# A change to a kernel

A Trainium2 kernel in raw Bass. Each change is traced through the code before it is run; then its result is given, and at the end why.

## The inputs

From the reference program:

~~~python
kernel_name = 'mk_seq_postln_d1_jaxref_r8_4c2d12'
_drawn_inputs = setup_inputs
def setup_inputs(seed: int=0):
    np.random.seed(seed)
    _w = jnp.asarray
    def _L0_attn_setup():
        import jax, jax.numpy as jnp
        import numpy as np
        HEADS = 4
        DIM_HEAD = 32
        EPS = 1e-05
        key = jax.random.key(seed)
        ks = jax.random.split(key, 6)
        b, n, dim = (8, 512, 128)
        hidden = HEADS * DIM_HEAD
        x = jax.random.normal(ks[0], (b, n, dim), dtype=jnp.float32)
        gamma = jnp.ones((1, 1, dim), dtype=jnp.float32)
        beta = jnp.zeros((1, 1, dim), dtype=jnp.float32)
        w_qkv = jax.random.normal(ks[1], (dim, hidden * 3), dtype=jnp.float32) / np.sqrt(dim)
        w_out = jax.random.normal(ks[2], (hidden, dim), dtype=jnp.float32) / np.sqrt(hidden)
        b_out = jnp.zeros((dim,), dtype=jnp.float32)
        return {'x': x, 'gamma': gamma, 'beta': beta, 'w_qkv': w_qkv, 'w_out': w_out, 'b_out': b_out}
    _L0_attn_in = _L0_attn_setup()
    def _L0_ffn_setup():
        import jax, jax.numpy as jnp
        import numpy as np
        B, S, D, H, E, K = (2, 256, 128, 256, 8, 2)
        key = jax.random.key(seed)
        ks = jax.random.split(key, 9)
        sc_d = 1.0 / np.sqrt(D)
        sc_h = 1.0 / np.sqrt(H)
        return {'x': jax.random.normal(ks[0], (B, S, D), dtype=jnp.float32), 'w_router': jax.random.normal(ks[1], (E, D), dtype=jnp.float32) * sc_d, 'Wg': jax.random.normal(ks[2], (E, H, D), dtype=jnp.float32) * sc_d, 'Wu': jax.random.normal(ks[3], (E, H, D), dtype=jnp.float32) * sc_d, 'Wd': jax.random.normal(ks[4], (E, D, H), dtype=jnp.float32) * sc_h, 'sg': jax.random.normal(ks[5], (H, D), dtype=jnp.float32) * sc_d, 'su': jax.random.normal(ks[6], (H, D), dtype=jnp.float32) * sc_d, 'sd': jax.random.normal(ks[7], (D, H), dtype=jnp.float32) * sc_h}
    _L0_ffn_in = _L0_ffn_setup()
    _d = {'L0_attn_x': _L0_attn_in['x'], 'L0_attn_gamma': _L0_attn_in['gamma'], 'L0_attn_beta': _L0_attn_in['beta'], 'L0_attn_w_qkv': _L0_attn_in['w_qkv'], 'L0_attn_w_out': _L0_attn_in['w_out'], 'L0_attn_b_out': _L0_attn_in['b_out'], 'L0_ffn_w_router': _L0_ffn_in['w_router'], 'L0_ffn_Wg': _L0_ffn_in['Wg'], 'L0_ffn_Wu': _L0_ffn_in['Wu'], 'L0_ffn_Wd': _L0_ffn_in['Wd'], 'L0_ffn_sg': _L0_ffn_in['sg'], 'L0_ffn_su': _L0_ffn_in['su'], 'L0_ffn_sd': _L0_ffn_in['sd']}
    _x0 = _d['L0_attn_x']
    _d['L0_attn_x'] = jax.random.normal(jax.random.fold_in(jax.random.key(seed), 1), (8, 512, 128), dtype=_x0.dtype)
    del _x0
    return _d
def setup_inputs(seed=0):
    import zlib
    import numpy as np
    out = dict(_drawn_inputs(seed))
    spreads = {'L0_attn_gamma': (1.0, 0.2), 'L0_attn_beta': (0.0, 0.1), 'L0_attn_b_out': (0.0, 0.1)}
    factors = {}
    for name, (base, spread) in spreads.items():
        noise = np.random.default_rng([zlib.crc32(name.encode()), seed]).standard_normal(out[name].shape)
        drawn = base * np.exp(spread * noise) if base else spread * noise
        out[name] = jnp.asarray(drawn.astype(out[name].dtype))
    for name, factor in factors.items():
        out[name] = (out[name] * factor).astype(out[name].dtype)
    return out
~~~

## The kernel

This version passes the check below. Parts that the changes do not touch are left out, as marked.

~~~python
import concourse.bass as bass
from concourse import mybir
from contextlib import ExitStack
class Tile:
    def __init__(self, t, parity):
        self.t, self.p = t, parity
    def next(self):
        return Tile(self.t + 1, 1 - self.p)
    def prev(self):
        return Tile(self.t - 1, 1 - self.p)
def build(nc, x_d, small_d, bout_d, experts_d, out_d):
    F32, F32R, U32 = mybir.dt.float32, mybir.dt.float32r, mybir.dt.uint32
    ALU = mybir.AluOpType
    ACT = mybir.ActivationFunctionType
    AX = mybir.AxisListType
    B, N, D = x_d.shape
    P = 128
    C = N // P
    NX = experts_d.shape[0]
    E = NX - 1
    H = (experts_d.shape[2]) // 3
    HH = H // P
    NH = NX * HH
    NG = E * HH
    HEADS, DH = 4, 32
    EPS = 1e-5
    LAST = B - 1
    R = 3
    LAG = 3
    WD = 2 * H
    ctx = ExitStack()
    with ctx:
        def sb(name, shape, dt=F32):
            return ctx.enter_context(nc.sbuf_tensor(name, shape, dt))
        def sem(name):
            return ctx.enter_context(nc.semaphore(name))
# ... lines 37 to 40 left out
        wk, wv, wout, wqT = (small[:, i * P:(i + 1) * P] for i in range(4))
        router_raw = small[:, 4 * P:4 * P + E]
        gamma = small[:, 4 * P + E:4 * P + E + 1]
        beta = small[:, 4 * P + E + 1:4 * P + E + 2]
# ... lines 45 to 49 left out
        neg_half = sb("neg_half", [P, C])
# ... lines 51 to 56 left out
        xhat = sb("xhat", [P, C, D])
        xnT = sb("xnT", [P, N])
        expT = sb("expT", [P, N])
        kneg = sb("kneg", [P, 1])
        ksum = sb("ksum", [P, 1])
        kinv = sb("kinv", [P, 1])
        probT = sb("probT", [P, N])
        prob = sb("prob", [P, C, P])
        av = sb("av", [P, P])
# ... lines 66 to 103 left out
        def bank(name):
            return ctx.enter_context(nc.psum_tensor(name, [P, N], F32))
        ps_g = [bank(f"ps_g{i}") for i in range(R)]
        ps_u = [bank(f"ps_u{i}") for i in range(R)]
        ps_y = bank("ps_y")
        ps_a = bank("ps_a")
        comb_dram = nc.dram_tensor("comb_dram", [B, C, E, P], F32, kind="Internal").ap()
        x_loaded = [sem(f"x_loaded{b}") for b in range(B)]
        small_loaded, bout_loaded = sem("small_loaded"), sem("bout_loaded")
        w_loaded = [sem(f"w_loaded{i}") for i in range(NX)]
        w_hi_done, w_lo_dve, w_lo_pool = sem("w_hi_done"), sem("w_lo_dve"), sem("w_lo_pool")
        router_hi_done, router_lo_done = sem("router_hi_done"), sem("router_lo_done")
        ident_zero, consts_done, mask_done = sem("ident_zero"), sem("consts_done"), sem("mask_done")
        mask_zero = sem("mask_zero")
        stats_all_done, mv_all_done = sem("stats_all_done"), sem("mv_all_done")
        vareps_all_done, rstd_all_done = sem("vareps_all_done"), sem("rstd_all_done")
        xhat_done, xhatT_done, xn_done = sem("xhat_done"), sem("xhatT_done"), sem("xn_done")
        k_done, kmax_done, exp_done = sem("k_done"), sem("kmax_done"), sem("exp_done")
        kinv_done, probT_done, probt_done = sem("kinv_done"), sem("probT_done"), sem("probt_done")
        prob_done, av_done, av_copied = sem("prob_done"), sem("av_done"), sem("av_copied")
        ctx_done, ctxm_done = sem("ctx_done"), sem("ctxm_done")
        ctxo_done, ctxo_copied = sem("ctxo_done"), sem("ctxo_copied")
# ... lines 126 to 134 left out
        topi_done, chosen_done, chosen_w_done = sem("topi_done"), sem("chosen_done"), sem("chosen_w_done")
        comb_done, combT_done, combT_copied = sem("comb_done"), sem("combT_done"), sem("combT_copied")
        comb_stored = sem("comb_stored")
        gate_loaded = [sem(f"gate_loaded{e}") for e in range(E)]
# ... lines 139 to 142 left out
        stats2_done, mv2_done = sem("stats2_done"), sem("mv2_done")
        vareps2_done, rstd2_done = sem("vareps2_done"), sem("rstd2_done")
        out_ready, out_stored = sem("out_ready"), sem("out_stored")
        class Slots:
            XT, K, Y, PROB, AV, CTX, CTXO, MIX, ATT, X1T, ROUTE, COMB = 0, 1, 4, 5, 6, 7, 8, 9, 10, 14, 15, 17
        class FirstSlots(Slots):
            COMB0, XT, K = 1, 2, 3
            PROB, AV, CTX, CTXO, MIX, ATT, X1T, ROUTE, COMB = 6, 7, 8, 9, 10, 11, 14, 15, 17
        SPLITS_DVE, SPLITS_POOL = [0, 1, 6, 7, 8], [2, 3, 4, 5]
        def bcast(ap, shape):
            return ap.to_broadcast(shape)
        waited = {e: sem(f"waited_{n}") for e, n in ((nc.vector, "dve"), (nc.gpsimd, "pool"), (nc.sync, "sp"))}
        def wait_apart(eng, semaphore, value):
            eng.wait_ge(semaphore, value)
            if not isinstance(value, int):
                eng.sem_inc(waited[eng], 1)
        block = ctx.enter_context(nc.Block())
        def steps(eng, step):
            step(Tile(0, 0), True, False)
            with eng.Fori(0, (B - 2) // 2) as i:
                step(Tile(i * 2 + 1, 1), False, False)
                step(Tile(i * 2 + 2, 0), False, False)
            step(Tile(LAST, LAST % 2), False, True)
        @block.sync
        def _(sp):
            x_view = x_d.rearrange("b (c p) d -> b p c d", p=P)
            def load_x(b):
                sp.dma_start(x_all[:, b, :, :], x_view[b]).then_inc(x_loaded[b], 16)
            def load_expert(e):
                sp.dma_start(w_raw[:, e, :], experts_d[e]).then_inc(w_loaded[e], 16)
# ... lines 173 to 181 left out
            def spread_gates(a):
                wait_apart(sp, combT_copied, a.t + 1)
                sp.dma_start(comb_dram[a.t].rearrange("c e n -> (c e) n"), combT[:, :]).then_inc(comb_stored, 16)
                wait_apart(sp, comb_stored, a.t * 16 + 16)
                for e in range(E):
                    if not (isinstance(a.t, int) and a.t == 0):
                        sp.wait_ge(gated_done, (a.t - 1) * NG + HH * (e + 1))
                    sp.dma_start(gate[:, e, :].rearrange("p (c n) -> p c n", c=C),
                                 comb_dram[a.t, :, e, :].partition_broadcast(P))\
                      .then_inc(gate_loaded[e], 16)
            def store(t):
                wait_apart(sp, out_ready, t.t + 1)
                sp.dma_start(out_d.rearrange("b (c p) d -> b p c d", p=P)[t.t], out_sb[:, :, :])\
                  .then_inc(out_stored, 16)
            def step(t, first, last):
                if first:
                    spread_gates(t)
                else:
                    store(t.prev())
                if not last:
                    spread_gates(t.next())
            steps(sp, step)
            store(Tile(LAST, 0))
            sp.wait_ge(out_stored, 16 * B)
        @block.gpsimd
        def _(pool):
            pool.memset(ident[:, :], 0.0).then_inc(ident_zero, 1)
            pool.memset(neg_half[:, :], -0.5)
            pool.memset(euler[:, :], 2.718281828459045)
            pool.iota(iota[:, :], pattern=[[1, E]], base=0, channel_multiplier=0)
            pool.wait_ge(ident_zero, 1)
            pool.affine_select(out=ident[:, :], in_=ident[:, :], compare_op=ALU.not_equal, fill=1.0,
                               base=0, pattern=[[-1, P]], channel_multiplier=1).then_inc(consts_done, 1)
            pool.wait_ge(consts_done, 1)
            def inverse_root(out, var, tmp, var_ready, n, tmp_done, done):
                wait_apart(pool, var_ready, n)
                pool.tensor_scalar(tmp, var, EPS, None, ALU.add).then_inc(tmp_done, 1)
                pool.wait_ge(tmp_done, n)
                pool.tensor_tensor(out, tmp, neg_half[:, :], ALU.pow).then_inc(done, 1)
            def twice_x(a):
                if isinstance(a.t, int) and a.t < 2:
                    pool.wait_ge(x_loaded[a.t], 16)
                    pool.wait_ge(bout_loaded, 16)
                if not (isinstance(a.t, int) and a.t == 0):
                    wait_apart(pool, res_done, a.t)
                pool.tensor_tensor(x_plus[:, :, :], x_all[:, a.t, :, :],
                                   bout[:, None, :].to_broadcast([P, C, D]), ALU.add).then_inc(x_plus_done, 1)
                wait_apart(pool, x_plus_done, a.t + 1)
                pool.tensor_tensor(x_twice[:, :, :], x_plus[:, :, :], x_all[:, a.t, :, :], ALU.add)\
                    .then_inc(x_twice_done, 1)
            def norm_x(b):
                inverse_root(rstd_all[:, b, :], mv_all[:, b, :, 1], vareps_all[:, b, :],
                             mv_all_done, b + 1, vareps_all_done, rstd_all_done)
            def split_weights(e):
                pool.wait_ge(w_hi_done, e + 1)
                pool.tensor_tensor(w_lo[:, e, :], w_raw[:, e, :], w_hi[:, e, :].bitcast(F32), ALU.subtract)\
                    .then_inc(w_lo_pool, 1)
            def norm1(a):
                inverse_root(rstd[:, :], mv[:, :, 1], vareps[:, :], mv_done, a.t + 1, vareps_done, rstd_done)
            def gap_power(a):
                pool.wait_ge(gap_done, a.t + 1)
                pool.tensor_tensor(gap_exp[:, :], euler[:, :], gap[:, :], ALU.pow).then_inc(gap_exp_done, 1)
            def norm2(t):
                inverse_root(rstd2[:, :], mv2[:, :, 1], vareps2[:, :], mv2_done, t.t + 1, vareps2_done, rstd2_done)
            norm_x(0)
            twice_x(Tile(0, 0))
            norm_x(1)
            for e in SPLITS_POOL:
                split_weights(e)
            norm1(Tile(0, 0))
            gap_power(Tile(0, 0))
            def gate_half(t, j):
                e = j // HH - 1
                n = t.t * NH + j
                if j % HH == 0:
                    pool.wait_ge(gate_loaded[e], t.t * 16 + 16)
                pool.wait_ge(hid_done, n + 1)
                if not (isinstance(n, int) and n < R):
                    pool.wait_ge(h_lo_done, n - R + 1)
                pool.tensor_tensor(gated[j % R][:, :], hid[j % R][:, :], gate[:, e, :], ALU.mult)\
                    .then_inc(gated_done, 1)
            def step(t, first, last):
                a = None if last else t.next()
                S = FirstSlots if first else Slots
                for j in range(NH):
                    if j >= HH:
                        gate_half(t, j)
                    if first:
                        if j >= 3 and j % 2 and j // 2 + 1 < B:
                            norm_x(j // 2 + 1)
                    if not last:
                        if j == 1:
                            twice_x(a)
                        if j == S.ATT + 2:
                            norm1(a)
                        if j == S.ROUTE:
                            gap_power(a)
                    if not first and j == S.Y + 4:
                        norm2(t.prev())
            steps(pool, step)
            norm2(Tile(LAST, 0))
        @block.scalar
        def _(act):
            act.wait_ge(small_loaded, 16)
            act.activation(router[:, 0:E], router_raw, ACT.Copy).then_inc(router_hi_done, 1)
            def split_weights(e):
                act.wait_ge(w_loaded[e], 16)
                act.activation(w_hi[:, e, :], w_raw[:, e, :], ACT.Copy).then_inc(w_hi_done, 1)
            def norm_out(a):
                act.wait_ge(xhatT_done, a.t + 1)
                act.activation(xnT[:, :], ps_a[:, :], ACT.Identity, bias=beta, scale=gamma)\
                   .then_inc(xn_done, 1)
            def exps(a):
                act.wait_ge(kmax_done, a.t + 1)
                act.activation(expT[:, :], ps_a[:, :], ACT.Exp, bias=kneg[:, :], accum_out=ksum[:, :])\
                   .then_inc(exp_done, 1)
            def copy(a, dst, src, ready, done):
                act.wait_ge(ready, a.t + 1)
                act.activation(dst, src, ACT.Copy).then_inc(done, 1)
            def copy_prob(a):
                copy(a, prob[:, :, :].rearrange("p c d -> p (c d)"), ps_a[:, :], probt_done, prob_done)
            def copy_ctxo(a):
                copy(a, ctxo[:, :], ps_a[:, 0:D], ctxo_done, ctxo_copied)
            def copy_mix(a):
                copy(a, mix[:, :], ps_a[:, 0:D], mix_done, mix_copied)
            def x1_high(a):
                copy(a, x1_hi[a.p][:, :], ps_a[:, :], x1T_done, x1_hi_done)
            def copy_combT(a):
                if not (isinstance(a.t, int) and a.t == 0):
                    act.wait_ge(comb_stored, a.t * 16)
                copy(a, combT[:, :], ps_a[0:C * E, 0:P], combT_done, combT_copied)
            def copy_y(t):
                act.wait_ge(down_done, t.t * NH + NH)
                act.activation(yT[:, :], ps_y[:, :], ACT.Copy).then_inc(y_copied, 1)
            zero = Tile(0, 0)
            norm_out(zero)
            split_weights(0)
            exps(zero)
            split_weights(1)
            split_weights(2)
            copy_prob(zero)
            split_weights(3)
            split_weights(4)
            split_weights(5)
            split_weights(6)
            copy_ctxo(zero)
            copy_mix(zero)
            split_weights(7)
            split_weights(8)
            x1_high(zero)
            def silu(t, j):
                n = t.t * NH + j
                act.wait_ge(g_done, n + 1)
                if not (isinstance(n, int) and n < R):
                    act.wait_ge(hid_done, n - R + 1)
                act.activation(act_g[j % R][:, :], ps_g[j % R][:, :], ACT.Silu).then_inc(silu_done, 1)
            def high(t, j):
                n = t.t * NH + j
                if j < HH:
                    act.wait_ge(hid_done, n + 1)
                else:
                    act.wait_ge(gated_done, t.t * NG + j - HH + 1)
                if not (isinstance(n, int) and n < R):
                    act.wait_ge(down_done, n - R + 1)
                act.activation(h_hi[j % R][:, :], gated[j % R][:, :], ACT.Copy).then_inc(h_hi_done, 1)
            def step(t, first, last):
                a = None if last else t.next()
                S = FirstSlots if first else Slots
                for j in range(NH):
                    if not first and j == LAG:
                        copy_y(t.prev())
                    if first and j == S.COMB0 + 1:
                        copy_combT(t)
                    if not last:
                        if j == S.XT + 1:
                            norm_out(a)
                        if j == S.PROB + 1:
                            copy_prob(a)
                        if j == S.CTXO + 1:
                            copy_ctxo(a)
                        if j == S.MIX + 1:
                            copy_mix(a)
                        if j == S.X1T + 1:
                            x1_high(a)
                    silu(t, j)
                    if j > 0:
                        high(t, j - 1)
                    elif not first:
                        high(t.prev(), NH - 1)
                    if not last and j == S.K + 1:
                        exps(a)
                if not last:
                    copy_combT(a)
# ... lines 375 to 378 left out
        def _(dve):
            dve.memset(head_mask[:, :], 0.0).then_inc(mask_zero, 1)
            dve.wait_ge(mask_zero, 1)
            for h in range(HEADS):
                s = slice(h * DH, (h + 1) * DH)
                last = dve.memset(head_mask[s, s], DH ** -0.5)
            last.then_inc(mask_done, 1)
            def chunk_stats(x, st, ready, value, st_done):
                dve.wait_ge(ready, value)
                for c in range(C):
                    last = dve.bn_stats(st[:, c, :], x[:, c, :])
                last.then_inc(st_done, 1)
            def chunk_means(st, m, n, st_done, m_done):
                wait_apart(dve, st_done, n)
                for c in range(C):
                    last = dve.bn_aggr(m[:, c, :], st[:, c, :])
                last.then_inc(m_done, 1)
            def normalise(a):
                dve.wait_ge(rstd_all_done, a.t + 1 if isinstance(a.t, int) and a.t < 2 else B)
                for c in range(C):
                    dve.tensor_scalar(xhat[:, c, :], x_all[:, a.t, c, :], mv_all[:, a.t, c, 0:1],
                                      rstd_all[:, a.t, c:c + 1], ALU.subtract, ALU.mult).then_inc(xhat_done, 1)
            def key_max(a):
                dve.wait_ge(k_done, a.t + 1)
                dve.tensor_reduce(kneg[:, :], ps_a[:, :], AX.X, ALU.max, negate=True).then_inc(kmax_done, 1)
            def probabilities(a):
                dve.wait_ge(exp_done, a.t + 1)
                dve.reciprocal(kinv[:, :], ksum[:, :]).then_inc(kinv_done, 1)
                dve.wait_ge(kinv_done, a.t + 1)
                dve.tensor_scalar(probT[:, :], expT[:, :], kinv[:, :], None, ALU.mult).then_inc(probT_done, 1)
            def copy_av(a):
                dve.wait_ge(av_done, a.t + 1)
                dve.tensor_scalar(av[:, :], ps_a[:, 0:P], gamma, beta, ALU.mult, ALU.add)\
                   .then_inc(av_copied, 1)
            def mask_heads(a):
                dve.wait_ge(ctx_done, a.t + 1)
                dve.tensor_tensor(ctxm[:, :], ps_a[:, 0:P], head_mask[:, :], ALU.mult).then_inc(ctxm_done, 1)
            def residual(a):
                dve.wait_ge(attn_done, a.t + 1)
                dve.wait_ge(x_twice_done, a.t + 1)
                dve.tensor_tensor(res[:, :, :].rearrange("p c d -> p (c d)"), ps_a[:, :],
                                  x_twice[:, :, :].rearrange("p c d -> p (c d)"), ALU.add).then_inc(res_done, 1)
            def first_stats(a):
                chunk_stats(res, stats, res_done, a.t + 1, stats_done)
            def first_means(a):
                chunk_means(stats, mv, a.t + 1, stats_done, mv_done)
            def first_norm(a):
                dve.wait_ge(rstd_done, a.t + 1)
                for c in range(C):
                    dve.tensor_scalar(x1[a.p][:, c, :], res[:, c, :], mv[:, c, 0:1], rstd[:, c:c + 1],
                                      ALU.subtract, ALU.mult).then_inc(x1_done, 1)
            def x1_low(a):
                dve.wait_ge(x1_hi_done, a.t + 1)
                dve.tensor_tensor(x1_lo[a.p][:, :], ps_a[:, :], x1_hi[a.p][:, :].bitcast(F32), ALU.subtract)\
                   .then_inc(x1_lo_done, 1)
            def best_two(a):
                dve.wait_ge(logits_done, a.t + 1)
                parts = ps_a[:, 0:C * 2 * E].rearrange("p (c two e) -> p c two e", c=C, two=2)
                dve.tensor_copy(logits_lo[:, :, :], parts[:, :, 1, :]).then_inc(logits_lo_copied, 1)
                dve.wait_ge(logits_lo_copied, a.t + 1)
                dve.tensor_tensor(logits[:, :, :], parts[:, :, 0, :], logits_lo[:, :, :], ALU.add)\
                   .then_inc(logits_copied, 1)
                wait_apart(dve, logits_copied, a.t + 1)
                for c in range(C):
                    last = dve.max(top[:, c, :], logits[:, c, :])
                last.then_inc(top_done, 1)
                dve.wait_ge(top_done, a.t + 1)
                dve.tensor_tensor(gap[:, :], top[:, :, 1], top[:, :, 0], ALU.subtract).then_inc(gap_done, 1)
            def mark_two(a):
                for c in range(C):
                    last = dve.max_index(topi[:, c, :], top[:, c, :], logits[:, c, :])
                last.then_inc(topi_done, 1)
                dve.wait_ge(topi_done, a.t + 1)
                dve.tensor_tensor(chosen[:, :, :, :], iota[:, None, None, :].to_broadcast([P, C, 2, E]),
                                  topi[:, :, 0:2, None].to_broadcast([P, C, 2, E]), ALU.is_equal)\
                   .then_inc(chosen_done, 1)
            def combine_weights(a):
                dve.wait_ge(gap_exp_done, a.t + 1)
                dve.tensor_scalar(den[:, :], gap_exp[:, :], 1.0, None, ALU.add).then_inc(den_done, 1)
                dve.wait_ge(den_done, a.t + 1)
                dve.reciprocal(weights[:, :, 0], den[:, :]).then_inc(w0_done, 1)
# ... lines 460 to 470 left out
            def last_residual(t):
                dve.wait_ge(y_turned, t.t + 1)
                dve.tensor_tensor(res2[:, :, :].rearrange("p c d -> p (c d)"), ps_a[:, :],
                                  x1[t.p][:, :, :].rearrange("p c d -> p (c d)"), ALU.add).then_inc(res2_done, 1)
            def last_stats(t):
                chunk_stats(res2, stats2, res2_done, t.t + 1, stats2_done)
            def last_means(t):
                chunk_means(stats2, mv2, t.t + 1, stats2_done, mv2_done)
            def last_norm(t):
                dve.wait_ge(rstd2_done, t.t + 1)
                if not (isinstance(t.t, int) and t.t == 0):
                    dve.wait_ge(out_stored, t.t * 16)
                for c in range(C):
                    last = dve.tensor_scalar(out_sb[:, c, :], res2[:, c, :], mv2[:, c, 0:1], rstd2[:, c:c + 1],
                                             ALU.subtract, ALU.mult)
                last.then_inc(out_ready, 1)
            def split_weights(e):
                dve.wait_ge(w_hi_done, e + 1)
                dve.tensor_tensor(w_lo[:, e, :], w_raw[:, e, :], w_hi[:, e, :].bitcast(F32), ALU.subtract)\
                   .then_inc(w_lo_dve, 1)
            def stats_x(b):
                chunk_stats(x_all[:, b, :, :], stats_all[:, b, :, :], x_loaded[b], 16, stats_all_done)
                chunk_means(stats_all[:, b, :, :], mv_all[:, b, :, :], b + 1, stats_all_done, mv_all_done)
            zero = Tile(0, 0)
            stats_x(0)
            dve.wait_ge(router_hi_done, 1)
            dve.tensor_tensor(router[:, E:], router_raw, router[:, 0:E].bitcast(F32), ALU.subtract)\
               .then_inc(router_lo_done, 1)
            normalise(zero)
            stats_x(1)
            split_weights(0)
            key_max(zero)
            probabilities(zero)
            split_weights(1)
            copy_av(zero)
            mask_heads(zero)
            split_weights(6)
            residual(zero)
            first_stats(zero)
            first_means(zero)
            split_weights(7)
            first_norm(zero)
            x1_low(zero)
            split_weights(8)
            best_two(zero)
            mark_two(zero)
            def product(t, j):
                n = t.t * NH + j
                dve.wait_ge(silu_done, n + 1)
                dve.wait_ge(u_done, n + 1)
                if not (isinstance(n, int) and n < R):
                    dve.wait_ge(h_lo_done, n - R + 1)
                dst = gated if j < HH else hid
                dve.tensor_tensor(dst[j % R][:, :], ps_u[j % R][:, :], act_g[j % R][:, :], ALU.mult)\
                   .then_inc(hid_done, 1)
            def low(t, j):
                n = t.t * NH + j
                dve.wait_ge(h_hi_done, n + 1)
                dve.tensor_tensor(h_lo[j % R][:, :], gated[j % R][:, :], h_hi[j % R][:, :].bitcast(F32),
                                  ALU.subtract).then_inc(h_lo_done, 1)
            def step(t, first, last):
                a = None if last else t.next()
                S = FirstSlots if first else Slots
                for j in range(NH):
                    if first:
                        if j == S.COMB0:
                            combine_weights(t)
                    elif j == S.Y + 1:
                        last_residual(t.prev())
                    if not last:
                        if j == S.XT:
                            normalise(a)
                        if j == S.K + 1:
                            key_max(a)
                        if j == S.K + 3:
                            probabilities(a)
                        if j == S.AV + 1:
                            copy_av(a)
                        if j == S.CTX + 1:
                            mask_heads(a)
                        if j == S.ATT + 1:
                            residual(a)
                        if j == S.ATT + 2:
                            first_stats(a)
                        if j == S.X1T:
                            first_norm(a)
                        if j == S.X1T + 1:
                            x1_low(a)
                        if j == S.ROUTE + 1:
                            best_two(a)
                        if j == S.COMB:
                            combine_weights(a)
                    if j >= 2:
                        low(t, j - 2)
                    elif not first:
                        low(t.prev(), NH - 2 + j)
                    product(t, j)
                    if not last:
                        if j == S.ATT + 2:
                            first_means(a)
                        if j == S.ROUTE + 1:
                            mark_two(a)
                    if first:
                        if j >= 2 and j % 2 == 0 and j // 2 + 1 < B:
                            stats_x(j // 2 + 1)
                    else:
                        if j == S.Y + 2:
                            last_stats(t.prev())
                        if j == S.Y + 3:
                            last_means(t.prev())
                        if j == S.Y + 6:
                            last_norm(t.prev())
            steps(dve, step)
            low(Tile(LAST, 1), NH - 2)
            low(Tile(LAST, 1), NH - 1)
            last_residual(Tile(LAST, 1))
            last_stats(Tile(LAST, 1))
            last_means(Tile(LAST, 1))
            last_norm(Tile(LAST, 1))
        @block.tensor
        def _(pe):
            def turn(dst, src, ready=None, count=0):
                for c in range(C):
                    if ready:
                        pe.wait_ge(ready, count + c + 1)
                    last = pe.transpose(dst[:, c * P:(c + 1) * P], src(c), ident[:, :])
                return last
            def turn_x(a):
                if not (isinstance(a.t, int) and a.t == 0):
                    pe.wait_ge(combT_copied, a.t)
                turn(ps_a, lambda c: xhat[:, c, :], xhat_done, a.t * C).then_inc(xhatT_done, 1)
            def keys(a):
                pe.wait_ge(xn_done, a.t + 1)
                pe.matmul(ps_a[:, :], wk, xnT[:, :], start=True, stop=True).then_inc(k_done, 1)
            def turn_prob(a):
                pe.wait_ge(probT_done, a.t + 1)
                if not (isinstance(a.t, int) and a.t < 2):
                    pe.wait_ge(res2_done, a.t - 1)
                turn(ps_a, lambda c: probT[:, c * P:(c + 1) * P]).then_inc(probt_done, 1)
            def weigh_x(a):
                pe.wait_ge(prob_done, a.t + 1)
                for c in range(C):
                    last = pe.matmul(ps_a[:, 0:P], xhat[:, c, :], prob[:, c, :], start=c == 0, stop=c == C - 1)
                last.then_inc(av_done, 1)
            def context(a):
                pe.wait_ge(av_copied, a.t + 1)
                pe.matmul(ps_a[:, 0:P], wv, av[:, :], start=True, stop=True).then_inc(ctx_done, 1)
            def context_out(a):
                pe.wait_ge(ctxm_done, a.t + 1)
                pe.matmul(ps_a[:, 0:D], ctxm[:, :], wout, start=True, stop=True).then_inc(ctxo_done, 1)
            def mix_queries(a):
                pe.wait_ge(ctxo_copied, a.t + 1)
                pe.matmul(ps_a[:, 0:D], wqT, ctxo[:, :], start=True, stop=True).then_inc(mix_done, 1)
            def attend(a):
                pe.wait_ge(mix_copied, a.t + 1)
                for c in range(C):
                    last = pe.matmul(ps_a[:, c * D:(c + 1) * D], xnT[:, c * P:(c + 1) * P], mix[:, :],
                                     start=True, stop=True)
                last.then_inc(attn_done, 1)
            def turn_x1(a):
                turn(ps_a, lambda c: x1[a.p][:, c, :], x1_done, a.t * C).then_inc(x1T_done, 1)
            def route(a):
                pe.wait_ge(x1_lo_done, a.t + 1)
                for c in range(C):
                    n, at = slice(c * P, (c + 1) * P), c * 2 * E
                    pe.matmul(ps_a[:, at:at + 2 * E], x1_hi[a.p][:, n], router[:, :],
                              start=True, stop=False, skip_group_check=True)
                    last = pe.matmul(ps_a[:, at:at + E], x1_lo[a.p][:, n], router[:, 0:E],
                                     start=False, stop=True, skip_group_check=True)
                last.then_inc(logits_done, 1)
            def turn_comb(a):
                pe.wait_ge(comb_done, a.t + 1)
                pe.transpose(ps_a[0:C * E, 0:P], comb[:, :, :].rearrange("p c e -> p (c e)"), ident[:, :])\
                    .then_inc(combT_done, 1)
            def turn_y(t, ready=None):
                pe.wait_ge(y_copied, t.t + 1)
                if ready:
                    pe.wait_ge(*ready)
                turn(ps_a, lambda c: yT[:, c * P:(c + 1) * P]).then_inc(y_turned, 1)
            def three(dst, e, col, hi, lo, start, stop):
                w = slice(col, col + P)
                pe.matmul(dst, w_hi[:, e, w], hi, start=start, stop=False)
                pe.matmul(dst, w_hi[:, e, w], lo, start=False, stop=False)
                return pe.matmul(dst, w_lo[:, e, w], hi, start=False, stop=stop)
            def up(t, j, first):
                e, h = j // HH, j % HH
                n = t.t * NH + j
                if j == 0:
                    pe.wait_ge(x1_lo_done, t.t + 1)
                if first and h == 0:
                    if e in SPLITS_DVE:
                        pe.wait_ge(w_lo_dve, SPLITS_DVE.index(e) + 1)
                    else:
                        pe.wait_ge(w_lo_pool, SPLITS_POOL.index(e) + 1)
                free = not (isinstance(n, int) and n < R)
                if free:
                    pe.wait_ge(silu_done, n - R + 1)
                three(ps_g[j % R][:, :], e, h * P, x1_hi[t.p][:, :], x1_lo[t.p][:, :], True, True)\
                    .then_inc(g_done, 1)
                if free:
                    pe.wait_ge(hid_done, n - R + 1)
                three(ps_u[j % R][:, :], e, H + h * P, x1_hi[t.p][:, :], x1_lo[t.p][:, :], True, True)\
                    .then_inc(u_done, 1)
            def down(t, j):
                e, h = j // HH, j % HH
                pe.wait_ge(h_lo_done, t.t * NH + j + 1)
                if j == 0 and not (isinstance(t.t, int) and t.t == 0):
                    pe.wait_ge(y_copied, t.t)
                three(ps_y[:, :], e, WD + h * P, h_hi[j % R][:, :], h_lo[j % R][:, :], j == 0, j == NH - 1)\
                    .then_inc(down_done, 1)
            def keep_clock(n):
                for _ in range(n):
                    pe.matmul(ps_y[:, 0:P], ident[:, :], ident[:, :], start=True, stop=True)
            zero = Tile(0, 0)
            pe.wait_ge(consts_done, 1)
            keep_clock(12)
            turn_x(zero)
            pe.wait_ge(small_loaded, 16)
            keep_clock(3)
            keys(zero)
            keep_clock(9)
            turn_prob(zero)
            keep_clock(3)
            weigh_x(zero)
            keep_clock(3)
            context(zero)
            keep_clock(2)
            context_out(zero)
            keep_clock(3)
            mix_queries(zero)
            keep_clock(3)
            attend(zero)
            keep_clock(14)
            turn_x1(zero)
            keep_clock(4)
            pe.wait_ge(router_lo_done, 1)
            route(zero)
            def step(t, first, last):
                a = None if last else t.next()
                S = FirstSlots if first else Slots
                for j in range(NH):
                    up(t, j, first)
                    if j == LAG + 1:
                        down(t, 0)
                    if j > LAG:
                        down(t, j - LAG)
                    elif j < LAG and not first:
                        down(t.prev(), NH - LAG + j)
                    if first:
                        if j == S.COMB0:
                            turn_comb(t)
                    if not first and j == S.Y:
                        turn_y(t.prev(), None if last else (exp_done, a.t + 1))
                    if not last:
                        if j == S.XT:
                            turn_x(a)
                        if j == S.K:
                            keys(a)
                        if j == S.PROB:
                            turn_prob(a)
                        if j == S.AV:
                            weigh_x(a)
                        if j == S.CTX:
                            context(a)
                        if j == S.CTXO:
                            context_out(a)
                        if j == S.MIX:
                            mix_queries(a)
                        if j == S.ATT:
                            attend(a)
                        if j == S.X1T:
                            turn_x1(a)
                        if j == S.ROUTE:
                            route(a)
                        if j == S.COMB:
                            turn_comb(a)
# ... lines 747 to 751 left out
def kernel(**inputs):
# ... lines 753 to 757 left out
    D = a["L0_attn_x"].shape[2]
    hidden = a["L0_attn_w_qkv"].shape[1] // 3
    w = a["L0_attn_w_qkv"]
    def up(m):
        return np.swapaxes(m, -1, -2)
    def down(m):
        m = np.swapaxes(m, -1, -2)
        m = m.reshape(*m.shape[:-2], m.shape[-2] // 128, 128, D)
        m = np.swapaxes(m, -3, -2)
        return m.reshape(*m.shape[:-2], -1)
# ... lines 768 to 779 left out
    args = [nc.dram_tensor(k, v.shape, mb.dt.from_np(v.dtype), kind="ExternalInput").ap()
            for k, v in arrays.items()]
    out = nc.dram_tensor("out", a["L0_attn_x"].shape, mb.dt.float32, kind="ExternalOutput").ap()
# ... lines 783 to 786 left out
~~~

## The check

Each version is built for the chip and then run in the instruction-level simulator with its race detector on. The run must end, and the outputs must be finite and agree with the reference within bounds. A version can fail by a data race, a semaphore race, a deadlock, NaN or inf, wrong values, a read of memory that it has not written, or a refusal by the build. The simulator fills memory that was never written with NaN and refuses most reads of bytes that still belong to an earlier tile.

## Change 1, to the kernel above

~~~diff
--- before.py
+++ after.py
@@ -107,6 +107,7 @@
         ps_u = [bank(f"ps_u{i}") for i in range(R)]
         ps_y = bank("ps_y")
         ps_a = bank("ps_a")
+        spare = ps_u[R - 1]
         comb_dram = nc.dram_tensor("comb_dram", [B, C, E, P], F32, kind="Internal").ap()
         x_loaded = [sem(f"x_loaded{b}") for b in range(B)]
         small_loaded, bout_loaded = sem("small_loaded"), sem("bout_loaded")
@@ -146,8 +147,8 @@
         class Slots:
             XT, K, Y, PROB, AV, CTX, CTXO, MIX, ATT, X1T, ROUTE, COMB = 0, 1, 4, 5, 6, 7, 8, 9, 10, 14, 15, 17
         class FirstSlots(Slots):
-            COMB0, XT, K = 1, 2, 3
-            PROB, AV, CTX, CTXO, MIX, ATT, X1T, ROUTE, COMB = 6, 7, 8, 9, 10, 11, 14, 15, 17
+            XT = K = PROB = AV = -NH
+            COMB0, CTX, CTXO, MIX, ATT, X1T, ROUTE, COMB = 1, 3, 4, 5, 6, 10, 11, 13
         SPLITS_DVE, SPLITS_POOL = [0, 1, 6, 7, 8], [2, 3, 4, 5]
         def bcast(ap, shape):
             return ap.to_broadcast(shape)
@@ -287,19 +288,19 @@
             def split_weights(e):
                 act.wait_ge(w_loaded[e], 16)
                 act.activation(w_hi[:, e, :], w_raw[:, e, :], ACT.Copy).then_inc(w_hi_done, 1)
-            def norm_out(a):
+            def norm_out(a, bank=ps_a):
                 act.wait_ge(xhatT_done, a.t + 1)
-                act.activation(xnT[:, :], ps_a[:, :], ACT.Identity, bias=beta, scale=gamma)\
+                act.activation(xnT[:, :], bank[:, :], ACT.Identity, bias=beta, scale=gamma)\
                    .then_inc(xn_done, 1)
-            def exps(a):
+            def exps(a, bank=ps_a):
                 act.wait_ge(kmax_done, a.t + 1)
-                act.activation(expT[:, :], ps_a[:, :], ACT.Exp, bias=kneg[:, :], accum_out=ksum[:, :])\
+                act.activation(expT[:, :], bank[:, :], ACT.Exp, bias=kneg[:, :], accum_out=ksum[:, :])\
                    .then_inc(exp_done, 1)
             def copy(a, dst, src, ready, done):
                 act.wait_ge(ready, a.t + 1)
                 act.activation(dst, src, ACT.Copy).then_inc(done, 1)
-            def copy_prob(a):
-                copy(a, prob[:, :, :].rearrange("p c d -> p (c d)"), ps_a[:, :], probt_done, prob_done)
+            def copy_prob(a, bank=ps_a):
+                copy(a, prob[:, :, :].rearrange("p c d -> p (c d)"), bank[:, :], probt_done, prob_done)
             def copy_ctxo(a):
                 copy(a, ctxo[:, :], ps_a[:, 0:D], ctxo_done, ctxo_copied)
             def copy_mix(a):
@@ -313,7 +314,7 @@
             def copy_y(t):
                 act.wait_ge(down_done, t.t * NH + NH)
                 act.activation(yT[:, :], ps_y[:, :], ACT.Copy).then_inc(y_copied, 1)
-            zero = Tile(0, 0)
+            zero, one = Tile(0, 0), Tile(1, 1)
             norm_out(zero)
             split_weights(0)
             exps(zero)
@@ -327,8 +328,11 @@
             copy_ctxo(zero)
             copy_mix(zero)
             split_weights(7)
+            norm_out(one, spare)
             split_weights(8)
+            exps(one, spare)
             x1_high(zero)
+            copy_prob(one, spare)
             def silu(t, j):
                 n = t.t * NH + j
                 act.wait_ge(g_done, n + 1)
@@ -398,17 +402,17 @@
                 for c in range(C):
                     dve.tensor_scalar(xhat[:, c, :], x_all[:, a.t, c, :], mv_all[:, a.t, c, 0:1],
                                       rstd_all[:, a.t, c:c + 1], ALU.subtract, ALU.mult).then_inc(xhat_done, 1)
-            def key_max(a):
+            def key_max(a, bank=ps_a):
                 dve.wait_ge(k_done, a.t + 1)
-                dve.tensor_reduce(kneg[:, :], ps_a[:, :], AX.X, ALU.max, negate=True).then_inc(kmax_done, 1)
+                dve.tensor_reduce(kneg[:, :], bank[:, :], AX.X, ALU.max, negate=True).then_inc(kmax_done, 1)
             def probabilities(a):
                 dve.wait_ge(exp_done, a.t + 1)
                 dve.reciprocal(kinv[:, :], ksum[:, :]).then_inc(kinv_done, 1)
                 dve.wait_ge(kinv_done, a.t + 1)
                 dve.tensor_scalar(probT[:, :], expT[:, :], kinv[:, :], None, ALU.mult).then_inc(probT_done, 1)
-            def copy_av(a):
+            def copy_av(a, bank=ps_a):
                 dve.wait_ge(av_done, a.t + 1)
-                dve.tensor_scalar(av[:, :], ps_a[:, 0:P], gamma, beta, ALU.mult, ALU.add)\
+                dve.tensor_scalar(av[:, :], bank[:, 0:P], gamma, beta, ALU.mult, ALU.add)\
                    .then_inc(av_copied, 1)
             def mask_heads(a):
                 dve.wait_ge(ctx_done, a.t + 1)
@@ -491,7 +495,7 @@
             def stats_x(b):
                 chunk_stats(x_all[:, b, :, :], stats_all[:, b, :, :], x_loaded[b], 16, stats_all_done)
                 chunk_means(stats_all[:, b, :, :], mv_all[:, b, :, :], b + 1, stats_all_done, mv_all_done)
-            zero = Tile(0, 0)
+            zero, one = Tile(0, 0), Tile(1, 1)
             stats_x(0)
             dve.wait_ge(router_hi_done, 1)
             dve.tensor_tensor(router[:, E:], router_raw, router[:, 0:E].bitcast(F32), ALU.subtract)\
@@ -504,16 +508,19 @@
             split_weights(1)
             copy_av(zero)
             mask_heads(zero)
+            normalise(one)
             split_weights(6)
             residual(zero)
             first_stats(zero)
             first_means(zero)
+            key_max(one, spare)
+            first_norm(zero)
+            probabilities(one)
+            x1_low(zero)
             split_weights(7)
-            first_norm(zero)
-            x1_low(zero)
-            split_weights(8)
             best_two(zero)
             mark_two(zero)
+            copy_av(one, spare)
             def product(t, j):
                 n = t.t * NH + j
                 dve.wait_ge(silu_done, n + 1)
@@ -571,6 +578,8 @@
                         if j == S.ROUTE + 1:
                             mark_two(a)
                     if first:
+                        if j == 2:
+                            split_weights(SPLITS_DVE[-1])
                         if j >= 2 and j % 2 == 0 and j // 2 + 1 < B:
                             stats_x(j // 2 + 1)
                     else:
@@ -595,22 +604,22 @@
                         pe.wait_ge(ready, count + c + 1)
                     last = pe.transpose(dst[:, c * P:(c + 1) * P], src(c), ident[:, :])
                 return last
-            def turn_x(a):
-                if not (isinstance(a.t, int) and a.t == 0):
+            def turn_x(a, bank=ps_a):
+                if not (isinstance(a.t, int) and a.t < 2):
                     pe.wait_ge(combT_copied, a.t)
-                turn(ps_a, lambda c: xhat[:, c, :], xhat_done, a.t * C).then_inc(xhatT_done, 1)
-            def keys(a):
+                turn(bank, lambda c: xhat[:, c, :], xhat_done, a.t * C).then_inc(xhatT_done, 1)
+            def keys(a, bank=ps_a):
                 pe.wait_ge(xn_done, a.t + 1)
-                pe.matmul(ps_a[:, :], wk, xnT[:, :], start=True, stop=True).then_inc(k_done, 1)
-            def turn_prob(a):
+                pe.matmul(bank[:, :], wk, xnT[:, :], start=True, stop=True).then_inc(k_done, 1)
+            def turn_prob(a, bank=ps_a):
                 pe.wait_ge(probT_done, a.t + 1)
                 if not (isinstance(a.t, int) and a.t < 2):
                     pe.wait_ge(res2_done, a.t - 1)
-                turn(ps_a, lambda c: probT[:, c * P:(c + 1) * P]).then_inc(probt_done, 1)
-            def weigh_x(a):
+                turn(bank, lambda c: probT[:, c * P:(c + 1) * P]).then_inc(probt_done, 1)
+            def weigh_x(a, bank=ps_a):
                 pe.wait_ge(prob_done, a.t + 1)
                 for c in range(C):
-                    last = pe.matmul(ps_a[:, 0:P], xhat[:, c, :], prob[:, c, :], start=c == 0, stop=c == C - 1)
+                    last = pe.matmul(bank[:, 0:P], xhat[:, c, :], prob[:, c, :], start=c == 0, stop=c == C - 1)
                 last.then_inc(av_done, 1)
             def context(a):
                 pe.wait_ge(av_copied, a.t + 1)
@@ -669,6 +678,8 @@
                     .then_inc(g_done, 1)
                 if free:
                     pe.wait_ge(hid_done, n - R + 1)
+                elif ps_u[j] is spare:
+                    pe.wait_ge(av_copied, 2)
                 three(ps_u[j % R][:, :], e, H + h * P, x1_hi[t.p][:, :], x1_lo[t.p][:, :], True, True)\
                     .then_inc(u_done, 1)
             def down(t, j):
@@ -681,7 +692,7 @@
             def keep_clock(n):
                 for _ in range(n):
                     pe.matmul(ps_y[:, 0:P], ident[:, :], ident[:, :], start=True, stop=True)
-            zero = Tile(0, 0)
+            zero, one = Tile(0, 0), Tile(1, 1)
             pe.wait_ge(consts_done, 1)
             keep_clock(12)
             turn_x(zero)
@@ -700,11 +711,16 @@
             mix_queries(zero)
             keep_clock(3)
             attend(zero)
-            keep_clock(14)
+            turn_x(one, spare)
+            keep_clock(3)
+            keys(one, spare)
+            keep_clock(6)
             turn_x1(zero)
-            keep_clock(4)
+            turn_prob(one, spare)
+            keep_clock(3)
             pe.wait_ge(router_lo_done, 1)
             route(zero)
+            weigh_x(one, spare)
             def step(t, first, last):
                 a = None if last else t.next()
                 S = FirstSlots if first else Slots
~~~

### Trace

1. Hunks in order.
 - `spare = ps_u[R - 1]` aliases `ps_u[2]`, one full bank.
 - `FirstSlots`: XT, K, PROB and AV become -18. COMB0 stays 1. CTX, CTXO, MIX, ATT, X1T, ROUTE, COMB become 3, 4, 5, 6, 10, 11, 13.
 - ACT: `norm_out`, `exps` and `copy_prob` take a `bank`, and the prologue runs them for tile 1 on `spare`.
 - DVE: `key_max` and `copy_av` take a `bank`. The prologue adds tile 1's `normalise`, `key_max`, `probabilities` and `copy_av`. `split_weights(8)` moves to j = 2 of the first step.
 - PE: four functions take a `bank`. `turn_x` skips its `combT_copied` wait for `a.t < 2`. `up` adds a wait on `av_copied` 2 before `ps_u[2]`. The prologue adds tile 1's `turn_x`, `keys`, `turn_prob` and `weigh_x`.

2. Constants: C = 4, E = 8, HH = 2, NX = 9, NH = 18, R = 3, LAG = 3. The class body reads `NH` from the enclosing function, which is legal Python. With -18, the tests j == -18, -17, -15 never hold for j in 0..17, so tile 1's front half runs once, in the prologue. Tiles 2 to 7 use `Slots` unchanged.

3. Can the prologue deadlock? PE order: `attend(0)`, `turn_x(1)`, `keys(1)`, `turn_x1(0)`, `turn_prob(1)`, `route(0)`, `weigh_x(1)`.
 - `turn_x(1)` needs `xhat_done` 5..8. `normalise(one)` sits after `mask_heads(zero)` and needs only `rstd_all_done` 2, from Pool's `norm_x(1)`.
 - `keys(1)` needs `xn_done` 2. ACT reaches `norm_out(one)` after `copy_mix(zero)` and split 7.
 - DVE `key_max(one)` needs `k_done` 2. `keys(1)` precedes `turn_x1(0)` on PE, so `first_norm(zero)` coming later on DVE makes no cycle.
 - `probabilities(one)` needs `exp_done` 2. ACT `exps(one)` comes before `x1_high(zero)`.
 - `turn_prob(1)` needs `probT_done` 2, already issued before `x1_low(zero)`. `route(0)` needs `x1_lo_done` 1, `weigh_x(1)` needs `prob_done` 2, `copy_av(one)` needs `av_done` 2. Every producer is earlier.
 - Pool's `norm1(0)` needs splits 2..5, that is `w_hi_done` up to 6, and ACT issues those before `copy_ctxo(zero)`. The chain ends.

4. Are single buffers overwritten early?
 - `xhat`: DVE passed `ctx_done` 1 in `mask_heads(zero)`, and `weigh_x(0)` precedes `context(0)` on PE. The Trainium skill (TensorE) says matmuls start and complete in program order.
 - `xnT`: rewritten after `xhatT_done` 2, which follows `attend(0)` on PE.
 - `kneg`: DVE has passed `exp_done` 1. `expT` and `ksum`: `kmax_done` 2 follows `probabilities(zero)`, whose result DVE has seen consumed through `av_done` 1.
 - `probT`: `av_done` 1 follows `turn_prob(0)`. `prob`: `probt_done` 2 follows `weigh_x(0)`. `av`: `av_done` 2 follows `context(0)`.
 All closed.

5. Is the `spare` bank safe? Transposes write it and `norm_out` reads it. `keys` waits `xn_done` 2. `key_max` reads, then `exps` after `kmax_done` 2, and `turn_prob` waits on `probT_done` 2, which follows both. `weigh_x` waits `prob_done` 2 and starts with `start=c == 0`. `copy_av` reads last. `up(0, 2)` has n = 2, so it is not free; `ps_u[2] is spare` holds and `pe.wait_ge(av_copied, 2)` precedes the write. For j = 0 and 1 the other banks are used. Closed.

6. Does moving split 8 break `w_lo_dve`? DVE order stays 0, 1, 6, 7, 8. `up` at j = 16 waits index 4 + 1 = 5, and `w_lo` of expert 8 is produced at j = 2. Closed.

7. Which wait left with tile 1's `turn_x`? Formerly it ran at j = 2 of the first step, right after `turn_comb(0)` at j = 1, and `pe.wait_ge(combT_copied, a.t)` with value 1 kept PE off `ps_a` until ACT had copied it. Now `turn_x(1)` is in the prologue on another bank, and `a.t < 2` drops the wait. What is the next `ps_a` write after `turn_comb(0)`?
 - j = 1: `pe.transpose(ps_a[0:C * E, 0:P], ...)` writes partitions 0..31, columns 0..127, and increments `combT_done`.
 - j = 2: `up(0, 2)` only; no `ps_a` access.
 - j = 3: `up(0, 3)`, then `context(1)`: `pe.matmul(ps_a[:, 0:P], wv, av[:, :], ...)`, covering the same bytes.

8. The reader is ACT's `copy_combT(0)`, at j == COMB0 + 1 = 2, before `silu(0, 2)`: `copy(a, combT[:, :], ps_a[0:C * E, 0:P], combT_done, combT_copied)`. Does some other wait order it before `context(1)`? PE's waits from j = 2 up to that matmul:
 - `av_copied` 2 in `up(0, 2)`, repeated in `context(1)`: set by DVE in its prologue, before `combine_weights(0)`.
 - `up(0, 3)`, n = 3: `silu_done` 1, set by `silu(0, 0)`; `hid_done` 1, set by `product(0, 0)`.
 - `w_lo_dve` 2 for expert 1 at j = 2: DVE prologue.
 ACT order is silu 0, silu 1, high 0, `copy_combT(0)`, silu 2. Only `silu_done` 3 or later would imply the copy, and that is waited for in `up(0, 5)`, n = 5. `down(0, 0)` starts at j = 4. Hidden lines of `combine_weights` run on DVE ahead of `comb_done`, and cannot wait for a copy that itself follows `comb_done`. So nothing orders the ACT read and the PE write.

9. The effect is more than formal. PE may write while ACT reads the same bank and quadrant, which the Trainium skill (PSUM) calls a collision that the chip does not arbitrate, or may write first, so that `combT` receives context values in place of routing weights. No other access repairs this.

10. Remaining slots of the first step. `mask_heads` at 4, `copy_ctxo` at 5, `copy_mix` at 6, `residual` at 7 each follow the PE slot by one and keep their semaphores. `norm1` at Pool j = 8 needs `mv_done` 2 from DVE's j = 8, after `product(0, 8)`, which `gate_half(0, 8)` needs as well. `gap_power` at 11 needs `best_two(1)`, at the head of DVE j = 12; `route(1)` at PE j = 11 feeds it. `turn_comb(1)` at 13 is followed by no PE `ps_a` write until `turn_x(2)`, which waits `combT_copied` 2. No deadlock appears.

11. Weighing: buffers, the spare bank and progress close. One fault stands: with tile 1's `turn_x` gone from the step, `context(1)` writes `ps_a` with no ordering after ACT's `copy_combT(0)`. The missing order is present on every schedule, so a race detector should report it; wrong values would only be possible and later. The forecast is a data race on `ps_a`.

Verdict before the run: it fails with a data race (chance of passing: 4 in 100).

### Result

The version failed with a data race.

~~~text
PsumBankConflict: PSUM bank conflict (core 0): Activation READ(ps_a) and the earlier PE WRITE(ps_a) both use PSUM bank 7, partitions 0-31, and nothing orders them: the earlier instruction is PE instruction #121 and engine Activation is only synchronized with PE instructions through #108.
Prior Instruction I-2701 :  PE Matmult wait:S[av_copied]>=2 out=[dt.float32@ps_a_set:[[512, 128], [1, 128]]] in=[dt.float32@av_set:[[128, 128], [1, 128]], dt.float32@small_set+128:[[522, 128], [1, 128]]] start_tensor_calc=True stop_tensor_calc=True tile_size=(128, 128) tile_position=(0, 0)  update:S[ctx_done]++1
Current Instruction I-784 : ACT Activation wait:S[combT_done]>=1 out=[dt.float32@combT_set:[[128, 32], [1, 128]]] in=[dt.float32@ps_a_set:[[512, 32], [1, 128]], 0, 1, 0] func=ActivationFunctionType.Copy  update:S[combT_copied]++1
~~~

## Trying a fix

Steps 7 and 8 found this fault: I-2701, the PE write by `context(1)`, and I-784, ACT's `copy_combT(0)`, meet in `ps_a`, bank 7, partitions 0-31. A repair needs `combT_copied` 1 before that matmul; waiting in `turn_x(1)` would deadlock, since it precedes `turn_comb(0)`.

~~~diff
--- before.py
+++ after.py
@@ -623,4 +623,6 @@
                 last.then_inc(av_done, 1)
             def context(a):
+                if isinstance(a.t, int) and a.t == 1:
+                    pe.wait_ge(combT_copied, 1)
                 pe.wait_ge(av_copied, a.t + 1)
                 pe.matmul(ps_a[:, 0:P], wv, av[:, :], start=True, stop=True).then_inc(ctx_done, 1)
~~~

The wait orders `context(1)` after ACT's read of `ps_a`; later tiles keep theirs in `turn_x`. ACT reaches `copy_combT(0)` after silu 0 and 1 and high 0, all fed before PE's j = 3, and `combT_done` 1 comes from j = 1, so no cycle arises. The second increment of `combT_copied` follows `turn_comb(1)`, after this wait. A fault hidden behind the first, perhaps in left-out lines, is the remaining risk, and a small one. Chance of passing: 90 in 100.

The patched version passed the check.

The pass confirms that the wait before `context(1)` orders the reported pair and that no deadlock or hidden fault shows in this check; the patched version was not run on a chip. It cures the fault and adds only the needed order, giving up any overlap of that matmul with `copy_combT(0)`. The step's `j == S.CTX` branch, before its call, could hold the wait too. The statement that a repair needs `combT_copied` 1 is too strict: a wait for `silu_done` 3 before `context(1)` would order the same pair, since ACT issues `silu(0, 2)` after `copy_combT(0)` and its input comes from PE's `up(0, 2)`.

## Why change 1 failed

Accesses by two engines to one PSUM bank and 32-partition quadrant must be ordered, and an overwrite must come after the last read of the old contents. Before the change, `pe.wait_ge(combT_copied, a.t)` in `turn_x(1)`, the next PE write after `turn_comb(0)`, protected the read. Now `context(1)` is the next write, and no wait on PE up to it covers the read. A chip is harmed too: the weights can be replaced before they are copied, or the two engines collide.

The trace in hindsight. The forecast was right. Steps 7 and 8 decided it: the wait that left with `turn_x(1)`, then the list of PE waits up to `context(1)`.

Step 8 has one false claim: "Only `silu_done` 3 or later would imply the copy", first waited for in `up(0, 5)`. `h_lo_done` 2, waited for by `down(0, 1)` at j = 4, implies it sooner: `low(0, 1)` waits `h_hi_done` 2, and ACT issues `high(0, 1)` after `copy_combT(0)`. That is still after j = 3, so the finding holds.

The remark on the hidden lines of `combine_weights` rested on reasoning, and the message agrees with it. The failing run stopped at the conflict and said nothing of step 10's later slots. The patched version keeps those slots and passed, so its run bears out the finding of no deadlock there.

To carry over. When the stage that opens a shared PSUM bank's reuse is moved away, find the next instruction that writes the old bank and check that some wait still orders it after the last reader.
